# A change to a kernel

A Trainium2 kernel in raw Bass. Each change is traced through the code before it is run; then its result is given, and at the end why.

## The inputs

From the reference program:

~~~python
kernel_name = 'mk_seq_postln_d1_jaxref_r4_6ea101'
~~~

The reference program's inputs, by name, type and shape:

~~~text
L0_attn_u: float32 [1, 4096, 512]
L0_attn_W_in: float32 [512, 2320]
L0_attn_conv_w: float32 [4, 1280]
L0_attn_conv_b: float32 [1280]
L0_attn_dt_bias: float32 [16]
L0_attn_A_log: float32 [16]
L0_attn_D: float32 [16]
L0_attn_norm_scale: float32 [1024]
L0_attn_W_out: float32 [1024, 512]
L0_ffn_W_up: float32 [2048, 512]
L0_ffn_b_up: float32 [2048]
L0_ffn_W_down: float32 [256, 2048]
L0_ffn_b_down: float32 [256]
L0_ffn_W_q: float32 [1024, 256]
L0_ffn_keys: float32 [8, 64, 2, 64]
L0_ffn_down_embed: float32 [4096, 256]
L0_ffn_up_embed: float32 [4096, 512]
~~~

## The kernel

This version passes the check below. Parts that the changes do not touch are left out, as marked.

~~~python
from contextlib import ExitStack
import numpy as np
import concourse.bass as bass
from concourse import mybir
F32 = mybir.dt.float32
U32 = mybir.dt.uint32
ALU = mybir.AluOpType
ACT = mybir.ActivationFunctionType
AX = mybir.AxisListType
P = 128
T = 4096
D = 512
DI = 1024
NS = 128
NH = 16
HD = 64
TAPS = 4
CONV = DI + 2 * NS
DPROJ = 2 * DI + 2 * NS + NH
DC = 2048
DP = 256
EH = 8
TOP = 8
NK = 64
HALF = 64
NE = NK * NK
ROW = DP + D
NT = T // P
KD = D // P
KC = CONV // P
KX = DI // P
PARTS = 3
KU = DC // P
DMA_SCRATCH = 8192
KP = DP // P
RING = 13
PICKS = EH * TOP
NG = 2 * EH
DTB = 8
EPS = 1e-5
BANK = 512
BUFS = 4
GROUPS = ("DD", "PPPD", "DD", "DDD", "PPD", "DDD", "PD", "DDD", "PDDD", "DDD", "DDD", "PDDD", "PDD", "PPPD", "PP", "PD", "PPPPD", "D", "PDD", "PPPPD", "D", "DD")
NEW = 4
LAG = 2
NGRP = len(GROUPS)
FIRST = [sum(len(x) for x in GROUPS[:g]) for g in range(NGRP + 1)]
KINDS = "".join(GROUPS)
PE_ROWS = [k for k in range(PICKS) if KINDS[k] == "P"]
DVE_ROWS = [k for k in range(PICKS) if KINDS[k] == "D"]
NPR = len(PE_ROWS)
assert FIRST[NGRP] == PICKS and FIRST[NEW] < RING
def rows_of(g, kind):
    return [k for k in range(FIRST[g], FIRST[g + 1]) if KINDS[k] == kind]
def build(nc, uT, u, W_in, W_out, W_upT, W_downT, W_q, keysT, embed, consts, iota8, conv_w, conv_b,
          dt_bias, A_log, D_cols, norm_cols, b_up, b_down, out):
    with ExitStack() as ctx:
        def sb(name, shape, dt=F32):
            return ctx.enter_context(nc.sbuf_tensor(name, shape, dt))
        def sem(name):
            return ctx.enter_context(nc.semaphore(name))
# ... lines 62 to 67 left out
        ident, later, upto, ones = (cst[:, n, :] for n in range(4))
# ... lines 69 to 75 left out
        small = sb("small", [P, 3, NH])
        steps = sb("steps", [P, NT, NH])
# ... lines 78 to 82 left out
        h1 = sb("h1", [P, 2, BANK])
        xc = sb("xc", [P, KC, P])
        zs = sb("zs", [P, DI])
        cur = sb("cur", [P, 2, NH])
        decay = sb("decay", [P, 3, NH])
        seg = sb("seg", [P, NH, P])
        bcb = sb("bcb", [P, 2, P])
        xdt = sb("xdt", [P, DI])
        xdec = sb("xdec", [P, DI])
        state = sb("state", [P, DI])
        x1 = sb("x1", [P, D])
        st6 = sb("st6", [P, 6])
        mv = sb("mv", [P, 2])
        sm = sb("sm", [P, 8])
# ... lines 97 to 107 left out
        raised = sb("raised", [P, EH, TOP])
        coef = sb("coef", [P, PICKS])
        scaled = sb("scaled", [P, BUFS, D])
        turned = sb("turned", [P, D])
        st6b = sb("st6b", [P, 6])
        mvb = sb("mvb", [P, 2])
        smb = sb("smb", [P, 2])
        uT_v = ut[:, :].rearrange("p (k c) -> p k c", k=KD)
        prob_v = prob[:, :, :].rearrange("p n k -> p (n k)")
        ixy = v1[:, :, :].rearrange("p (b n) k -> p b (n k)", b=2)
# ... lines 118 to 122 left out
        u_tok = zs[:, D:DI]
        x1T = zs[:, 0:D].rearrange("p (k c) -> p k c", k=KD)
        hT = zs[:, D + DP:DI].rearrange("p (k c) -> p k c", k=KP)
        allsc = xdt[:, 0:BANK].rearrange("p (n c) -> p n c", n=EH)
        hot = xdt[:, :].rearrange("p (g k a) -> p g k a", g=NG, a=TOP)
        x1_new = xdt[:, 0:D]
        total, obuf = acc[:, 0, :], acc[:, 1, :]
        bank = [ctx.enter_context(nc.psum_tensor(f"bank{n}", [P, BANK], F32)) for n in range(8)]
        Z_BANKS, SEG_BANKS, XT_BANKS, MISC, YOFF_BANKS = (0, 2), (4, 1, 0, 2), (4, 1), 0, (2, 0)
        Y_BANKS, ST_BANKS, YT_BANKS, OP, XBC_BANKS = (6, 7), (4, 1), (2, 0), 6, (7, 2, 0)
        X1T, UP_BANKS, DOWN, HT, SIM_BANKS, SUM, BACK = 6, (4, 1, 7, 2), 6, 6, (7, 6), 5, 2
        running = bank[3]
        XR_BANKS = (4, 1, 4)
        stage = ring[:, :, :].rearrange("p a b -> p (a b)")
        WQ_END = NG * DP + NG * NK
# ... lines 138 to 150 left out
        out_done = sem("out_done")
# ... lines 152 to 160 left out
            sem(n) for n in ("hist_ok", "raw_ok", "tap_ok", "xc_ok", "z_ok", "am_ok", "e_ok", "dec_ok"))
        xr_mm, xr_ok, skip_ok = sem("xr_mm"), sem("xr_ok"), sem("skip_ok")
        h1_copied, h1_turned = sem("h1_copied"), sem("h1_turned")
        yT_ok, sq_ok, rms_ok, ln_ok, x1T_ok, h1_ok, hT_ok, exp_ok, hcur_ok, coef_ok, scaled_ok, turned_ok, ln2_ok, saved_ok = (
            sem(n) for n in ("yT_ok", "sq_ok", "rms_ok", "ln_ok", "x1T_ok", "h1_ok", "hT_ok", "exp_ok", "hcur_ok",
                             "coef_ok", "scaled_ok", "turned_ok", "ln2_ok", "saved_ok"))
        cur_ok, conv_ok, cbm_ok, xdt_ok, g_ok, xdec_ok, yoff_ok, y_half, y_ok, dcy_ok, st_ok, rr_ok, bn_ok, x1_ok, h_ok = (
            sem(n) for n in ("cur_ok", "conv_ok", "cbm_ok", "xdt_ok", "g_ok", "xdec_ok", "yoff_ok", "y_half", "y_ok",
                             "dcy_ok", "st_ok", "rr_ok", "bn_ok", "x1_ok", "h_ok"))
        top1_ok, found_ok, pair_ok, top2_ok, pick_ok, ixy_ok, idx_ok, soft_ok, dot_ok, row_used, sum_ok, r2_ok, o_ok = (
            sem(n) for n in ("top1_ok", "found_ok", "pair_ok", "top2_ok", "pick_ok", "ixy_ok", "idx_ok", "soft_ok", "dot_ok",
# ... lines 172 to 174 left out
        def _(sp):
            def load_u_block(b):
                sp.dma_start(u_stage[b % 2], uT[b * DTB:(b + 1) * DTB].rearrange("t p (k c) -> p t k c", k=KD))\
                    .then_inc(ublk_in[b % 2], 16)
            sp.dma_start(wq_stage, W_q.rearrange("(g n) c -> n g c", n=HALF)).then_inc(wq_in, 16)
            sp.dma_start(key_stage, keysT).then_inc(wq_in, 16)
            load_u_block(0)
            sp.dma_start(ut[:, :], uT[0]).then_inc(ut_in, 16)
            sp.wait_ge(keyw_mm, 4)
            sp.wait_ge(dt_mm, 2)
            load_u_block(1)
            for b in range(2, NT // DTB):
                sp.wait_ge(dt_mm, 2 * b - 2)
                load_u_block(b)
            sp.wait_ge(y_ok, 2)
            sp.dma_start(u_tok, u[0]).then_inc(utok_in, 16)
            def load_ut(i):
                sp.wait_ge(z_mm, 2 * i)
                sp.dma_start(ut[:, :], uT[bass.ds(i, 1)].rearrange("t p c -> p (t c)")).then_inc(ut_in, 16)
            def load_u(i):
                sp.wait_ge(y_ok, 2 * i + 2)
                sp.dma_start(u_tok, u[bass.ds(i, 1)].rearrange("t p c -> p (t c)")).then_inc(utok_in, 16)
            def store(t):
                sp.wait_ge(o_ok, t + 1)
                sp.dma_start(out[bass.ds(t, 1)].rearrange("t p c -> p (t c)"), obuf).then_inc(out_done, 16)
            load_ut(1)
            load_u(1)
            load_ut(2)
            for i in range(2, NT - 1):
                load_u(i)
                load_ut(i + 1)
                store(i - 2)
            load_u(NT - 1)
            store(NT - 3)
            store(NT - 2)
            store(NT - 1)
            sp.wait_ge(out_done, 16 * NT + 16)
        @block.gpsimd
        def _(pool):
            pool.memset(epsc[:, :], EPS).then_inc(zeroed, 1)
            pool.memset(smb[:, :], 0.0).then_inc(out_done, 16)
            pool.memset(state[:, :], 0.0).then_inc(zeroed, 1)
            pool.memset(raw[:, :, 0:TAPS - 1], 0.0).then_inc(zeroed, 1)
            def gathers(t, half, first):
                pool.wait_ge(idx_ok, t + 1)
                for k in range(PICKS):
                    j, of = (k - RING, t) if k >= RING else (max(range(k, PICKS, RING)), t - 1)
                    if k >= RING or not first:
                        if j in PE_ROWS:
                            pool.wait_ge(scaled_ok, NPR * of + PE_ROWS.index(j) + 1)
                        else:
                            pool.wait_ge(row_used, len(DVE_ROWS) * of + DVE_ROWS.index(j) + 1)
                    pool.indirect_dma_start(
                        out=ring[:, k % RING, :], out_offset=None, in_=embed,
                        in_offset=bass.IndirectOffsetOnAxis(ap=idx[:, half, k:k + 1], axis=0))\
                        .then_inc(row_in[k % RING], 16)
            gathers(0, 0, True)
            for j in range(0, (NT - 2) // 2):
                gathers(2 * j + 1, 1, False)
                gathers(2 * j + 2, 0, False)
            gathers(NT - 1, 1, False)
        @block.tensor
        def _(pe):
# ... lines 238 to 257 left out
            def turn_dt(b):
                pe.wait_ge(dt_copied, 2 * b + 2)
                for j in range(DTB):
                    at = dt_stage[j // (DTB // 2)]
                    col = j % (DTB // 2) * P
                    m = pe.transpose(bank[dt_banks[0]][:, j * NH:(j + 1) * NH], at[0:NH, col:col + P],
                                     ident[0:NH, 0:NH])
                m.then_inc(dt_turned, 1)
# ... lines 266 to 294 left out
            def z_proj(i, b):
                if b == 0:
                    pe.wait_ge(tap_ok, PARTS * (i + 1))
                for k in range(KD):
                    m = pe.matmul(bank[Z_BANKS[b]][:, :], uT_v[:, k, :], w_in[:, k, b * BANK:(b + 1) * BANK],
                                  start=(k == 0), stop=(k == KD - 1))
                m.then_inc(z_mm, 1)
            def step_sums(i, b):
                if b >= 2:
                    pe.wait_ge(z_ok, 2 * i + b - 1)
                pe.wait_ge(am_ok, 4 * i + b + 1)
                pe.matmul(bank[SEG_BANKS[b]][:, :], later, seg[:, 4 * b:4 * b + 4, :],
                          start=True, stop=True).then_inc(seg_mm, 1)
            def turn_x(i):
# ... lines 309 to 315 left out
                pe.wait_ge(e_ok, 4 * i + 3)
                pe.transpose(bank[MISC][:, 0:P], xc[:, KX, :], ident)
                pe.matmul(bank[MISC][:, P:2 * P], xc[:, KX, :], xc[:, KX + 1, :], start=True, stop=True)
                pe.matmul(bank[MISC][:, 2 * P:2 * P + NH], upto, cur[:, 1, :], start=True, stop=True)
                pe.matmul(bank[MISC][:, 2 * P + NH:2 * P + 2 * NH], later, cur[:, 1, :], start=True, stop=True)
                pe.matmul(bank[MISC][:, 3 * P:3 * P + NH], ones, cur[:, 1, :], start=True, stop=True)\
                    .then_inc(cb_mm, 1)
            def y_off(i, first):
                if first:
                    pe.wait_ge(zeroed, 3)
                else:
                    pe.wait_ge(st_ok, 2 * i)
                pe.wait_ge(e_ok, 4 * i + 4)
                for b in range(2):
                    if b == 1:
                        pe.wait_ge(dec_ok, 4 * i + 4)
                    m = pe.matmul(bank[YOFF_BANKS[b]][:, :], xc[:, KX + 1, :], state[:, b * BANK:(b + 1) * BANK],
                                  start=True, stop=True)
                m.then_inc(yoff_mm, 1)
# ... lines 335 to 352 left out
            def state_in(i):
                pe.wait_ge(dec_ok, 4 * i + 4)
                for b in range(2):
                    pe.wait_ge(xdec_ok, 2 * i + b + 1)
                    pe.matmul(bank[ST_BANKS[b]][:, :], btok, xdec[:, b * BANK:(b + 1) * BANK],
                              start=True, stop=True).then_inc(st_mm, 1)
            def turn_y(i):
                pe.wait_ge(y_ok, 2 * i + 2)
                for c in range(KX):
                    m = pe.transpose(bank[YT_BANKS[c // 4]][:, (c % 4) * P:(c % 4 + 1) * P], y[:, c * P:(c + 1) * P],
                                     ident)
                    if c % 4 == 3:
                        m.then_inc(yT_mm, 1)
            def out_proj(i, first, b):
                if first and b == 0:
                    pe.wait_ge(const_made, KX)
                pe.wait_ge(yT_ok, 2 * i + b + 1)
                for c in range(4 * b, 4 * b + 4):
                    m = pe.matmul(bank[OP][:, :], yT[:, c * P:(c + 1) * P], w_out[:, c, :],
                                  start=(c == 0), stop=(c == KX - 1))
                if b == 1:
                    m.then_inc(op_mm, 1)
            def turn_x1(i):
                pe.wait_ge(x1_ok, i + 1)
                for k in range(KD):
                    m = pe.transpose(bank[X1T][:, k * P:(k + 1) * P], x1_new[:, k * P:(k + 1) * P], ident)
                m.then_inc(x1T_mm, 1)
            def up_proj(i, b, first, ahead):
                if b == 0:
                    if first:
                        pe.wait_ge(w_up_in, 16)
                    pe.wait_ge(x1T_ok, i + 1)
                if b < 2:
                    pe.wait_ge(st_ok, 2 * i + b + 1)
                elif ahead:
                    pe.wait_ge(tap_ok, PARTS * (i + 1) + b - 1)
                for k in range(KD):
                    m = pe.matmul(bank[UP_BANKS[b]][:, :], x1T[:, k, :], w_up[:, k, b * BANK:(b + 1) * BANK],
                                  start=(k == 0), stop=(k == KD - 1))
                m.then_inc(h1_mm, 1)
            def turn_up(i, b):
                pe.wait_ge(h1_copied, 4 * i + b + 1)
                for c in range(4):
                    m = pe.transpose(bank[UP_BANKS[b]][:, c * P:(c + 1) * P], h1[:, b % 2, c * P:(c + 1) * P], ident)
                m.then_inc(h1_turned, 1)
# ... lines 398 to 407 left out
            def turn_h(i, ahead):
                pe.wait_ge(h_ok, i + 1)
                for c in range(KP):
                    m = pe.transpose(bank[HT][:, c * P:(c + 1) * P], h[:, c * P:(c + 1) * P], ident)
                m.then_inc(hT_mm, 1)
            def key_scores(i, b):
                if b == 0:
                    pe.wait_ge(hT_ok, i + 1)
                for c in range(KP):
                    m = pe.matmul(bank[SIM_BANKS[b]][:, :], hT[:, c, :], w_key[:, c, b * BANK:(b + 1) * BANK],
                                  start=(c == 0), stop=(c == KP - 1))
                m.then_inc(sim_mm, 1)
# ... lines 420 to 430 left out
            def turn_back(t):
                pe.wait_ge(turned_ok, t + 1)
                for c in range(KD):
                    m = pe.transpose(bank[BACK][:, c * P:(c + 1) * P], turned[:, c * P:(c + 1) * P], ident)
                m.then_inc(back_mm, 1)
            def tile(i, first, ahead):
                def old(*which):
                    for g in which:
                        if not first:
                            weighted(i - 1, g, False)
                def new(*which):
                    for g in which:
                        weighted(i, g, first)
# ... lines 444 to 534 left out
        def _(act):
# ... lines 536 to 549 left out
            def copy_dt(b):
                for half in range(2):
                    act.wait_ge(dt_mm, 2 * b + half + 1)
                    act.activation(dt_stage[half][0:NH, :], bank[dt_banks[half]][0:NH, :], ACT.Copy).then_inc(dt_copied, 1)
            def soft_parts(n):
                act.wait_ge(dt_raw, 1 if n == 0 else NT // DTB)
                act.activation(soft_buf[n][0].rearrange("p (t c) -> p t c", c=NH), steps[:, soft_tiles[n], :], ACT.Abs)\
                    .then_inc(dt_act, 1)
                act.wait_ge(dt_act, 2 * n + 1)
                act.activation(soft_buf[n][0], soft_buf[n][0], ACT.Exp, scale=-1.0).then_inc(dt_act, 1)
# ... lines 560 to 565 left out
            def coefs(t, g):
                if g == 0:
                    act.wait_ge(soft_ok, 4 * t + 4)
                act.wait_ge(dot_ok, NGRP * t + g + 1)
                for k in range(FIRST[g], FIRST[g + 1]):
                    m = act.activation(coef[:, k:k + 1], prob_v[:, k:k + 1], ACT.Silu, scale=zp[:, k:k + 1])
                m.then_inc(coef_ok, 1)
                mine = rows_of(g, "P")
                if mine:
                    act.wait_ge(coef_ok, NGRP * t + g + 1)
                for k in mine:
                    n = NPR * t + PE_ROWS.index(k)
                    if n >= BUFS:
                        act.wait_ge(row_pe, n - BUFS + 1)
                    act.activation(scaled[:, n % BUFS, :], ring[:, k % RING, DP:ROW], ACT.Copy, scale=coef[:, k:k + 1])\
                        .then_inc(scaled_ok, 1)
            def sum_out(t):
                act.wait_ge(row_pe, NPR * (t + 1))
                if t > 0:
                    act.wait_ge(back_mm, t)
                act.activation(turned[:, :], bank[SUM][:, :], ACT.Copy).then_inc(turned_ok, 1)
            def xbc_copy(i, part):
                if part == 0 and i > 0:
                    act.wait_ge(y_mm, i)
                act.wait_ge(xr_mm, 3 * i + part + 1)
                n = min(4, KC - 4 * part)
                act.activation(seg[:, 4 * part:4 * part + n, :],
                               bank[XR_BANKS[part]][:, 0:n * P].rearrange("p (a c) -> p a c", a=n), ACT.Copy)\
                    .then_inc(xr_ok, 1)
# ... lines 595 to 607 left out
            def conv_silu(i):
                act.wait_ge(conv_ok, PARTS * 3 * (i + 1))
                act.activation(xc[:, :, :], xc[:, :, :], ACT.Silu).then_inc(xc_ok, 1)
                act.activation(raw[:, :, 0:TAPS - 1], raw[:, :, P:P + TAPS - 1], ACT.Copy).then_inc(hist_ok, 1)
            def skip_term(i):
                act.wait_ge(xc_ok, i + 1)
                act.wait_ge(hist_ok, i + 1)
                for c in range(KX):
                    m = act.activation(xskip[:, c, :], xc[:, c, :], ACT.Copy, scale=dcol[:, c:c + 1])
                m.then_inc(skip_ok, 1)
            def masked_steps(i, which, first):
                act.wait_ge(cur_ok, 2 * i + 2)
                if not first:
                    act.wait_ge(hp_mm, i)
                for hh in which:
                    m = act.activation(seg[:, hh, :], upto, ACT.Copy, scale=cur[:, 1, hh:hh + 1])
                    if hh % 4 == 3:
                        m.then_inc(am_ok, 1)
            def gate(i, first, b):
                act.wait_ge(z_mm, 2 * i + b + 1)
                if b == 0 and not first:
                    act.wait_ge(sim_mm, 2 * i)
                act.activation(zs[:, b * BANK:(b + 1) * BANK], bank[Z_BANKS[b]][:, :], ACT.Silu).then_inc(z_ok, 1)
            def decays(i, first):
# ... lines 632 to 635 left out
                act.wait_ge(cb_mm, i + 1)
                act.activation(decay[:, 0, :], bank[MISC][:, 2 * P:2 * P + NH], ACT.Exp).then_inc(dec_ok, 1)
                act.activation(decay[:, 1, :], bank[MISC][:, 3 * P:3 * P + NH], ACT.Exp).then_inc(dec_ok, 1)
                act.activation(decay[:, 2, :], bank[MISC][:, 2 * P + NH:2 * P + 2 * NH], ACT.Exp).then_inc(dec_ok, 1)
# ... lines 640 to 644 left out
            def end_decay(i, which):
                act.wait_ge(xdt_ok, 2 * i + 2)
                act.wait_ge(dec_ok, 4 * i + 3)
                for hh in which:
                    m = act.activation(xdec[:, hh * HD:(hh + 1) * HD], xdt[:, hh * HD:(hh + 1) * HD], ACT.Copy,
                                       scale=decay[:, 2, hh:hh + 1])
                m.then_inc(xdec_ok, 1)
            def state_decay(i, which):
                act.wait_ge(yoff_mm, i + 1)
                act.wait_ge(dec_ok, 4 * i + 2)
                for hh in which:
                    m = act.activation(state[:, hh * HD:(hh + 1) * HD], state[:, hh * HD:(hh + 1) * HD], ACT.Copy,
                                       scale=decay[:, 1, hh:hh + 1])
                m.then_inc(dcy_ok, 1)
            def turn_y(i):
                for b in range(2):
                    act.wait_ge(yT_mm, 2 * i + b + 1)
                    if b == 0:
                        act.wait_ge(st_mm, 2 * i + 2)
                    act.activation(yT[:, b * BANK:(b + 1) * BANK], bank[YT_BANKS[b]][:, :], ACT.Identity).then_inc(yT_ok, 1)
            def gated_squares(i):
                act.wait_ge(yT_mm, 2 * i + 2)
                act.activation(y[:, :], y[:, :], ACT.Square, accum_out=sm[:, 0:1]).then_inc(sq_ok, 1)
            def gated_rms(i):
                act.wait_ge(sq_ok, i + 1)
                act.activation(sm[:, 1:2], sm[:, 0:1], ACT.Sqrt, scale=1.0 / DI, bias=epsc[:, :]).then_inc(rms_ok, 1)
            def deviation(i):
                act.wait_ge(bn_ok, 4 * i + 3)
                act.activation(sm[:, 3:4], mv[:, 1:2], ACT.Sqrt, bias=epsc[:, :]).then_inc(ln_ok, 1)
            def turn_x1(i):
                act.wait_ge(x1T_mm, i + 1)
                act.activation(x1T, bank[X1T][:, :].rearrange("p (a c) -> p a c", a=KD), ACT.Copy).then_inc(x1T_ok, 1)
            def up_copy(i, b):
                act.wait_ge(h1_mm, 4 * i + b + 1)
                if 4 * i + b >= 2:
                    act.wait_ge(h1_turned, 4 * i + b - 1)
                act.activation(h1[:, b % 2, :], bank[UP_BANKS[b]][:, :], ACT.Copy).then_inc(h1_copied, 1)
            def up_silu(i, b):
                act.wait_ge(h1_turned, 4 * i + b + 1)
                for c in range(4 * b, 4 * b + 4):
                    m = act.activation(h1T[:, c, :], bank[UP_BANKS[b]][:, (c % 4) * P:(c % 4 + 1) * P], ACT.Silu,
                                       bias=bup[:, c:c + 1])
                m.then_inc(h1_ok, 1)
            def turn_h(i):
                act.wait_ge(hT_mm, i + 1)
                act.activation(hT, bank[HT][:, 0:DP].rearrange("p (a c) -> p a c", a=KP), ACT.Copy).then_inc(hT_ok, 1)
            def soft_exp(i):
                act.wait_ge(soft_ok, 4 * i + 1)
                act.activation(raised[:, :, :], raised[:, :, :], ACT.Exp).then_inc(exp_ok, 1)
            def back_sqrt(t):
                act.wait_ge(sum_ok, 3 * t + 3)
                act.activation(smb[:, 0:1], mvb[:, 1:2], ACT.Sqrt, bias=epsc[:, :]).then_inc(ln2_ok, 1)
            def hand_over(i, first):
                act.wait_ge(h_ok, i + 1)
                if not first:
                    act.wait_ge(dot_ok, NGRP * i)
                act.activation(hcur[:, :], h[:, :], ACT.Copy).then_inc(hcur_ok, 1)
            def save_x1(i, first):
                act.wait_ge(x1_ok, i + 1)
                if not first:
                    act.wait_ge(row_used, len(DVE_ROWS) * i - len(DVE_ROWS) + 1)
                act.activation(x1[:, :], x1_new, ACT.Copy).then_inc(saved_ok, 1)
            def tile(i, first, ahead):
                def old(*which):
                    for g in which:
                        if not first:
                            coefs(i - 1, g)
                def new(*which):
                    for g in which:
                        coefs(i, g)
# ... lines 715 to 726 left out
                up_copy(i, 0)
                old(8)
                up_silu(i, 0)
                save_x1(i, first)
                up_copy(i, 1)
                up_silu(i, 1)
                up_copy(i, 2)
# ... lines 734 to 782 left out
                new(3)
                if ahead:
                    deviation(i + 1)
            for b in range(3):
                xbc_copy(0, b)
            for b in range(3):
                inputs(0, b)
# ... lines 790 to 805 left out
            deviation(0)
            copy_dt(3)
            soft_parts(1)
            tile(0, True, True)
            for i in range(1, NT - 1):
                tile(i, False, True)
            tile(NT - 1, False, False)
            for g in range(NEW, NGRP):
                coefs(NT - 1, g)
            sum_out(NT - 1)
            back_sqrt(NT - 1)
        @block.vector
        def _(dve):
            for c in range(2 * KP):
                dve.wait_ge(keyw_mm, c + 1)
# ... lines 821 to 823 left out
            def raw_dt(b):
                dve.wait_ge(dt_turned, b + 1)
                dve.tensor_tensor(steps[:, b * DTB:(b + 1) * DTB, :],
                                  bank[dt_banks[0]][:, 0:DTB * NH].rearrange("p (t n) -> p t n", n=NH),
                                  small[:, 0:1, :].to_broadcast([P, DTB, NH]), ALU.add).then_inc(dt_raw, 1)
            def softplus(n):
                e, p, r = soft_buf[n]
                x = steps[:, soft_tiles[n], :].rearrange("p a b -> p (a b)")
                at = 16 * n
                dve.wait_ge(dt_act, 2 * n + 2)
                dve.tensor_scalar(r, e, 2.0, None, ALU.add).then_inc(dt_dve, 1)
                dve.wait_ge(dt_dve, at + 1)
                dve.reciprocal(r, r).then_inc(dt_dve, 1)
                dve.wait_ge(dt_dve, at + 2)
                dve.tensor_tensor(r, e, r, ALU.mult).then_inc(dt_dve, 1)
                dve.wait_ge(dt_dve, at + 3)
                dve.tensor_tensor(e, r, r, ALU.mult).then_inc(dt_dve, 1)
                dve.wait_ge(dt_dve, at + 4)
                dve.tensor_scalar(p, e, 1.0 / 17, None, ALU.mult).then_inc(dt_dve, 1)
                for m, odd in enumerate((15, 13, 11, 9, 7, 5, 3)):
                    dve.wait_ge(dt_dve, at + 5 + m)
                    dve.scalar_tensor_tensor(out=p, in0=p, scalar=1.0 / odd, in1=e, op0=ALU.add, op1=ALU.mult)\
                        .then_inc(dt_dve, 1)
                dve.wait_ge(dt_dve, at + 12)
                dve.scalar_tensor_tensor(out=p, in0=p, scalar=1.0, in1=r, op0=ALU.add, op1=ALU.mult)\
                    .then_inc(dt_dve, 1)
                dve.tensor_scalar(x, x, 0.0, 0.5, ALU.max, ALU.mult).then_inc(dt_dve, 1)
                dve.wait_ge(dt_dve, at + 14)
                dve.tensor_tensor(p, p, x, ALU.add).then_inc(dt_dve, 1)
                dve.wait_ge(dt_dve, at + 15)
                dve.tensor_scalar(x, p, 2.0, None, ALU.mult).then_inc(dt_dve, 1)
                dve.wait_ge(dt_dve, at + 16)
            raw_dt(0)
            softplus(0)
            dve.wait_ge(expa_made, 1)
            dve.wait_ge(zeroed, 3)
            def heads(ap):
                return ap.rearrange("p (n c) -> p n c", c=HD)
            def time_steps(i):
                dt_i = steps[:, bass.ds(i, 1), :]
                dve.tensor_scalar(cur[:, 0:1, :], dt_i, 1.0, None, ALU.mult).then_inc(cur_ok, 1)
                dve.scalar_tensor_tensor(out=cur[:, 1:2, :], in0=dt_i, scalar=-1.0, in1=small[:, 2:3, :],
                                         op0=ALU.mult, op1=ALU.mult).then_inc(cur_ok, 1)
            def convolve(i, j, part):
                if j == 0:
                    dve.wait_ge(tap_ok, PARTS * i + part + 1)
                else:
                    dve.wait_ge(conv_ok, PARTS * (3 * i + j - 1) + part + 1)
                for c in range(4 * part, min(4 * part + 4, KC)):
                    m = dve.scalar_tensor_tensor(out=xc[:, c, :], in0=raw[:, c, j:j + P], scalar=taps[:, c, j:j + 1],
                                                 in1=xc[:, c, :], op0=ALU.mult, op1=ALU.add)
                m.then_inc(conv_ok, 1)
            def scaled_x(i):
                for b in range(2):
                    dve.wait_ge(xT_mm, 2 * i + b + 1)
                    dve.tensor_tensor(heads(xdt[:, b * BANK:(b + 1) * BANK]), heads(bank[XT_BANKS[b]][:, :]),
                                      cur[:, 0, 8 * b:8 * b + 8].unsqueeze(2).to_broadcast([P, 8, HD]),
                                      ALU.mult).then_inc(xdt_ok, 1)
            def masked_products(i):
                dve.wait_ge(dec_ok, 4 * i + 4)
                dve.tensor_tensor(cbm, cbm, upto, ALU.mult).then_inc(cbm_ok, 1)
                dve.wait_ge(e_ok, 4 * i + 4)
                dve.wait_ge(cbm_ok, i + 1)
                dve.tensor_tensor(seg[:, :, :], seg[:, :, :], cbm.unsqueeze(1).to_broadcast([P, NH, P]),
                                  ALU.mult).then_inc(g_ok, 1)
            def scan_out(i, b):
                dve.wait_ge(yoff_mm, i + 1)
                dve.wait_ge(xdec_ok, 2 * i + 2)
                dve.wait_ge(y_mm, i + 1)
                half = slice(b * BANK, (b + 1) * BANK)
                dve.tensor_tensor(heads(y[:, half]), heads(bank[YOFF_BANKS[b]][:, :]),
                                  decay[:, 0, 8 * b:8 * b + 8].unsqueeze(2).to_broadcast([P, 8, HD]),
                                  ALU.mult).then_inc(yoff_ok, 1)
            def scan_add(i, b):
                half = slice(b * BANK, (b + 1) * BANK)
                dve.wait_ge(yoff_ok, 2 * i + b + 1)
                dve.tensor_tensor(y[:, half], y[:, half], bank[Y_BANKS[b]][:, :], ALU.add).then_inc(y_half, 1)
            def scan_gate(i, b):
                half = slice(b * BANK, (b + 1) * BANK)
                dve.wait_ge(z_ok, 2 * i + 2)
                dve.wait_ge(y_half, 2 * i + b + 1)
                dve.tensor_tensor(y[:, half], y[:, half], zs[:, half], ALU.mult).then_inc(y_ok, 1)
            def new_state(i):
                dve.wait_ge(dcy_ok, 2 * i + 2)
                for b in range(2):
                    dve.wait_ge(st_mm, 2 * i + b + 1)
                    dve.tensor_tensor(state[:, b * BANK:(b + 1) * BANK], state[:, b * BANK:(b + 1) * BANK],
                                      bank[ST_BANKS[b]][:, :], ALU.add).then_inc(st_ok, 1)
            def residual(i):
                dve.wait_ge(rms_ok, i + 1)
                dve.reciprocal(sm[:, 2:3], sm[:, 1:2]).then_inc(rr_ok, 1)
                dve.wait_ge(rr_ok, i + 1)
                dve.wait_ge(op_mm, i + 1)
                dve.wait_ge(utok_in, 16 * i + 16)
                dve.scalar_tensor_tensor(out=x1_new, in0=bank[OP][:, :], scalar=sm[:, 2:3], in1=u_tok,
                                         op0=ALU.mult, op1=ALU.add).then_inc(bn_ok, 1)
                dve.wait_ge(bn_ok, 4 * i + 1)
                dve.bn_stats(st6[:, :], x1_new).then_inc(bn_ok, 1)
                dve.wait_ge(bn_ok, 4 * i + 2)
                dve.bn_aggr(mv[:, :], st6[:, :]).then_inc(bn_ok, 1)
            def norm1(i):
                dve.wait_ge(ln_ok, i + 1)
                dve.reciprocal(sm[:, 4:5], sm[:, 3:4]).then_inc(bn_ok, 1)
                dve.wait_ge(bn_ok, 4 * i + 4)
                dve.tensor_scalar(x1_new, x1_new, mv[:, 0:1], sm[:, 4:5], ALU.subtract, ALU.mult).then_inc(x1_ok, 1)
            def private(i, first):
                dve.wait_ge(hp_mm, i + 1)
                if not first:
                    dve.wait_ge(hcur_ok, i)
                dve.tensor_tensor(h[:, :], bank[DOWN][:, 0:DP], bdown[:, :], ALU.add).then_inc(h_ok, 1)
            def top_half(i, b):
                dve.wait_ge(sim_mm, 2 * i + b + 1)
                for g in range(8 * b, 8 * b + 8):
                    m = dve.max(out=v1[:, g, :], in_=bank[SIM_BANKS[b]][:, (g % 8) * NK:(g % 8 + 1) * NK])
                m.then_inc(top1_ok, 1)
            def find_half(i, b):
                dve.wait_ge(top1_ok, 2 * i + b + 1)
                for g in range(8 * b, 8 * b + 8):
                    m = dve.max_index(i1[:, g, :], v1[:, g, :], bank[SIM_BANKS[b]][:, (g % 8) * NK:(g % 8 + 1) * NK])
                m.then_inc(found_ok, 1)
            def pair_sums(i):
                dve.wait_ge(top1_ok, 2 * i + 2)
                dve.wait_ge(saved_ok, i + 1)
                dve.tensor_tensor(allsc.rearrange("p n (a b) -> p n a b", a=TOP),
                                  v1[:, 0:EH, :].unsqueeze(3).to_broadcast([P, EH, TOP, TOP]),
                                  v1[:, EH:NG, :].unsqueeze(2).to_broadcast([P, EH, TOP, TOP]), ALU.add).then_inc(pair_ok, 1)
            def top_pairs(i):
                dve.wait_ge(pair_ok, i + 1)
                for n in range(EH):
                    m = dve.max(out=v2[:, n, :], in_=allsc[:, n, :])
                m.then_inc(top2_ok, 1)
            def shifted(i):
                dve.wait_ge(top2_ok, 4 * i + 1)
                dve.tensor_tensor(raised[:, :, :], v2[:, :, :], v2[:, :, 0:1].to_broadcast([P, EH, TOP]), ALU.subtract)\
                    .then_inc(soft_ok, 1)
            def find_pairs(i):
                dve.wait_ge(top2_ok, 4 * i + 1)
                for n in range(EH):
                    m = dve.max_index(pk[:, n, :], v2[:, n, :], allsc[:, n, :])
                m.then_inc(top2_ok, 1)
            def places(i):
                dve.wait_ge(top2_ok, 4 * i + 2)
                dve.tensor_scalar(place[:, 1, :, :], pk[:, :, :], TOP - 1, None, ALU.bitwise_and).then_inc(top2_ok, 1)
                dve.wait_ge(top2_ok, 4 * i + 3)
                dve.tensor_scalar(pk[:, :, :], pk[:, :, :], 3, None, ALU.logical_shift_right).then_inc(top2_ok, 1)
            def picked(i):
                dve.wait_ge(found_ok, 2 * i + 2)
                dve.wait_ge(top2_ok, 4 * i + 4)
                for n in range(TOP):
                    dve.scalar_tensor_tensor(out=hot[:, :, :, n], in0=place[:, :, :, :].rearrange("p b n k -> p (b n) k"),
                                             scalar=float(n), in1=i1[:, :, n:n + 1].to_broadcast([P, NG, TOP]),
                                             op0=ALU.is_equal, op1=ALU.mult).then_inc(pick_ok, 1)
            def numbers(i):
                dve.wait_ge(pick_ok, TOP * (i + 1))
                dve.tensor_reduce(ixy[:, :, :], hot.rearrange("p (b n) k a -> p b (n k) a", b=2), AX.X, ALU.add).then_inc(ixy_ok, 1)
                dve.wait_ge(ixy_ok, i + 1)
                dve.scalar_tensor_tensor(out=idx[:, bass.ds(i % 2, 1), :], in0=ixy[:, 0:1, :], scalar=float(NK), in1=ixy[:, 1:2, :],
                                         op0=ALU.mult, op1=ALU.add).then_inc(idx_ok, 1)
            def softmax(i, first):
# ... lines 983 to 989 left out
                dve.tensor_tensor(prob[:, :, :], raised[:, :, :], psm[:, 1, :].unsqueeze(2).to_broadcast([P, EH, TOP]),
                                  ALU.mult).then_inc(soft_ok, 1)
            def uses(k):
                return len(range(k % RING, PICKS, RING))
            def dot(t, k, last):
                dve.wait_ge(row_in[k % RING], 16 * (uses(k) * t + k // RING + 1))
                m = dve.scalar_tensor_tensor(out=ring[:, k % RING, 0:DP], in0=ring[:, k % RING, 0:DP], scalar=1.0,
                                             in1=hcur[:, :], op0=ALU.mult, op1=ALU.mult, accum_out=zp[:, k:k + 1])
                if last:
                    m.then_inc(dot_ok, 1)
            def weigh(t, k, first):
                n = DVE_ROWS.index(k)
                if n == 0:
                    dve.wait_ge(saved_ok, t + 1)
                if n > 0 or not first:
                    dve.wait_ge(row_used, len(DVE_ROWS) * t + n)
                if n == len(DVE_ROWS) - 1 and not first:
                    dve.wait_ge(o_ok, t)
                dve.scalar_tensor_tensor(out=total if n == len(DVE_ROWS) - 1 else running[:, :],
                                         in0=ring[:, k % RING, DP:ROW], scalar=coef[:, k:k + 1],
                                         in1=x1[:, :] if n == 0 else running[:, :],
                                         op0=ALU.mult, op1=ALU.add).then_inc(row_used, 1)
            def weigh_all(t, g, first):
                for n in range(g - LAG + 1, g + 1):
                    mine = rows_of(n, "D")
                    if mine:
                        dve.wait_ge(coef_ok, NGRP * t + n + 1)
                    for k in mine:
                        weigh(t, k, first)
            def group(t, g, first):
# ... lines 1020 to 1024 left out
                for n in range(max(len(mine), len(late))):
                    if n < len(mine):
                        dot(t, mine[n], n == len(mine) - 1)
                    if n < len(late):
                        if n == 0:
                            dve.wait_ge(coef_ok, NGRP * t + g - LAG + 1)
                        weigh(t, late[n], first)
            def back_sum(t):
                dve.wait_ge(row_used, len(DVE_ROWS) * (t + 1))
                dve.wait_ge(back_mm, t + 1)
                dve.tensor_tensor(total, total, bank[BACK][:, :], ALU.add).then_inc(sum_ok, 1)
                dve.wait_ge(sum_ok, 3 * t + 1)
                dve.bn_stats(st6b[:, :], total).then_inc(sum_ok, 1)
                dve.wait_ge(sum_ok, 3 * t + 2)
                dve.bn_aggr(mvb[:, :], st6b[:, :]).then_inc(sum_ok, 1)
            def back_norm(t):
                dve.wait_ge(ln2_ok, t + 1)
                dve.reciprocal(smb[:, 1:2], smb[:, 0:1]).then_inc(r2_ok, 1)
                dve.wait_ge(r2_ok, t + 1)
                dve.wait_ge(out_done, 16 * t + 16)
                dve.tensor_scalar(obuf, total, mvb[:, 0:1], smb[:, 1:2], ALU.subtract, ALU.mult)\
                    .then_inc(o_ok, 1)
            def tile(i, first, ahead):
                def old(*which):
                    for g in which:
                        if not first:
                            group(i - 1, g, False)
                def new(*which):
                    for g in which:
                        group(i, g, first)
# ... lines 1055 to 1058 left out
                if ahead:
                    convolve(i + 1, 0, 1)
                    convolve(i + 1, 0, 2)
                    time_steps(i + 1)
                old(8)
                if ahead:
                    convolve(i + 1, 1, 0)
# ... lines 1066 to 1117 left out
                    back_norm(i - 1)
                if ahead:
                    norm1(i + 1)
            time_steps(0)
            for j in range(TAPS - 1):
                for part in range(PARTS):
                    convolve(0, j, part)
# ... lines 1125 to 1137 left out
            norm1(0)
            raw_dt(3)
            softplus(1)
            tile(0, True, True)
            for i in range(1, NT - 1):
                tile(i, False, True)
            tile(NT - 1, False, False)
# ... lines 1145 to 1149 left out
def kernel(L0_attn_u, L0_attn_W_in, L0_attn_conv_w, L0_attn_conv_b, L0_attn_dt_bias, L0_attn_A_log, L0_attn_D,
# ... lines 1151 to 1154 left out
    def a(x):
        return np.asarray(x)
    def c(x):
        return np.ascontiguousarray(x)
    def rows(x):
        return c(np.broadcast_to(a(x)[None, :], (P, x.shape[0])))
    def cols(x, n):
        return c(a(x).reshape(n, P).T)
# ... lines 1163 to 1188 left out
    args = [nc.dram_tensor(n, x.shape, mybir.dt.from_np(x.dtype), kind="ExternalInput").ap() for n, x in arrays.items()]
    args.append(nc.dram_tensor("out", (NT, P, D), F32, kind="ExternalOutput").ap())
# ... lines 1191 to 1194 left out
~~~

## The check

Each version is built for the chip and then run in the instruction-level simulator with its race detector on. The run must end, and the outputs must be finite and agree with the reference within bounds. A version can fail by a data race, a semaphore race, a deadlock, NaN or inf, wrong values, a read of memory that it has not written, or a refusal by the build. The simulator fills memory that was never written with NaN and refuses most reads of bytes that still belong to an earlier tile.

## Change 1, to the kernel above

~~~diff
--- before.py
+++ after.py
@@ -83,7 +83,7 @@
         h1 = sb("h1", [P, 2, BANK])
         xc = sb("xc", [P, KC, P])
         zs = sb("zs", [P, DI])
-        cur = sb("cur", [P, 2, NH])
+        decs = sb("decs", [P, NT, NH])
         decay = sb("decay", [P, 3, NH])
         seg = sb("seg", [P, NH, P])
         bcb = sb("bcb", [P, 2, P])
@@ -108,10 +108,9 @@
         raised = sb("raised", [P, EH, TOP])
         coef = sb("coef", [P, PICKS])
         scaled = sb("scaled", [P, BUFS, D])
-        turned = sb("turned", [P, D])
         st6b = sb("st6b", [P, 6])
         mvb = sb("mvb", [P, 2])
-        smb = sb("smb", [P, 2])
+        smb = sb("smb", [P, 3])
         uT_v = ut[:, :].rearrange("p (k c) -> p k c", k=KD)
         prob_v = prob[:, :, :].rearrange("p n k -> p (n k)")
         ixy = v1[:, :, :].rearrange("p (b n) k -> p b (n k)", b=2)
@@ -125,7 +124,8 @@
         hT = zs[:, D + DP:DI].rearrange("p (k c) -> p k c", k=KP)
         allsc = xdt[:, 0:BANK].rearrange("p (n c) -> p n c", n=EH)
         hot = xdt[:, :].rearrange("p (g k a) -> p g k a", g=NG, a=TOP)
-        x1_new = xdt[:, 0:D]
+        turned = h1[:, 0, :]
+        x1_raw = xdt[:, 0:D]
         total, obuf = acc[:, 0, :], acc[:, 1, :]
         bank = [ctx.enter_context(nc.psum_tensor(f"bank{n}", [P, BANK], F32)) for n in range(8)]
         Z_BANKS, SEG_BANKS, XT_BANKS, MISC, YOFF_BANKS = (0, 2), (4, 1, 0, 2), (4, 1), 0, (2, 0)
@@ -161,11 +161,11 @@
             sem(n) for n in ("hist_ok", "raw_ok", "tap_ok", "xc_ok", "z_ok", "am_ok", "e_ok", "dec_ok"))
         xr_mm, xr_ok, skip_ok = sem("xr_mm"), sem("xr_ok"), sem("skip_ok")
         h1_copied, h1_turned = sem("h1_copied"), sem("h1_turned")
-        yT_ok, sq_ok, rms_ok, ln_ok, x1T_ok, h1_ok, hT_ok, exp_ok, hcur_ok, coef_ok, scaled_ok, turned_ok, ln2_ok, saved_ok = (
+        yT_ok, sq_ok, rms_ok, ln_ok, x1T_ok, h1_ok, hT_ok, exp_ok, hcur_ok, coef_ok, scaled_ok, turned_ok, ln2_ok = (
             sem(n) for n in ("yT_ok", "sq_ok", "rms_ok", "ln_ok", "x1T_ok", "h1_ok", "hT_ok", "exp_ok", "hcur_ok",
-                             "coef_ok", "scaled_ok", "turned_ok", "ln2_ok", "saved_ok"))
-        cur_ok, conv_ok, cbm_ok, xdt_ok, g_ok, xdec_ok, yoff_ok, y_half, y_ok, dcy_ok, st_ok, rr_ok, bn_ok, x1_ok, h_ok = (
-            sem(n) for n in ("cur_ok", "conv_ok", "cbm_ok", "xdt_ok", "g_ok", "xdec_ok", "yoff_ok", "y_half", "y_ok",
+                             "coef_ok", "scaled_ok", "turned_ok", "ln2_ok"))
+        decs_ok, conv_ok, cbm_ok, xdt_ok, g_ok, xdec_ok, yoff_ok, y_half, y_ok, dcy_ok, st_ok, rr_ok, bn_ok, x1_ok, h_ok = (
+            sem(n) for n in ("decs_ok", "conv_ok", "cbm_ok", "xdt_ok", "g_ok", "xdec_ok", "yoff_ok", "y_half", "y_ok",
                              "dcy_ok", "st_ok", "rr_ok", "bn_ok", "x1_ok", "h_ok"))
         top1_ok, found_ok, pair_ok, top2_ok, pick_ok, ixy_ok, idx_ok, soft_ok, dot_ok, row_used, sum_ok, r2_ok, o_ok = (
             sem(n) for n in ("top1_ok", "found_ok", "pair_ok", "top2_ok", "pick_ok", "ixy_ok", "idx_ok", "soft_ok", "dot_ok",
@@ -316,9 +316,9 @@
                 pe.wait_ge(e_ok, 4 * i + 3)
                 pe.transpose(bank[MISC][:, 0:P], xc[:, KX, :], ident)
                 pe.matmul(bank[MISC][:, P:2 * P], xc[:, KX, :], xc[:, KX + 1, :], start=True, stop=True)
-                pe.matmul(bank[MISC][:, 2 * P:2 * P + NH], upto, cur[:, 1, :], start=True, stop=True)
-                pe.matmul(bank[MISC][:, 2 * P + NH:2 * P + 2 * NH], later, cur[:, 1, :], start=True, stop=True)
-                pe.matmul(bank[MISC][:, 3 * P:3 * P + NH], ones, cur[:, 1, :], start=True, stop=True)\
+                pe.matmul(bank[MISC][:, 2 * P:2 * P + NH], upto, decs[:, i, :], start=True, stop=True)
+                pe.matmul(bank[MISC][:, 2 * P + NH:2 * P + 2 * NH], later, decs[:, i, :], start=True, stop=True)
+                pe.matmul(bank[MISC][:, 3 * P:3 * P + NH], ones, decs[:, i, :], start=True, stop=True)\
                     .then_inc(cb_mm, 1)
             def y_off(i, first):
                 if first:
@@ -375,7 +375,7 @@
             def turn_x1(i):
                 pe.wait_ge(x1_ok, i + 1)
                 for k in range(KD):
-                    m = pe.transpose(bank[X1T][:, k * P:(k + 1) * P], x1_new[:, k * P:(k + 1) * P], ident)
+                    m = pe.transpose(bank[X1T][:, k * P:(k + 1) * P], x1[:, k * P:(k + 1) * P], ident)
                 m.then_inc(x1T_mm, 1)
             def up_proj(i, b, first, ahead):
                 if b == 0:
@@ -583,7 +583,7 @@
                 act.wait_ge(row_pe, NPR * (t + 1))
                 if t > 0:
                     act.wait_ge(back_mm, t)
-                act.activation(turned[:, :], bank[SUM][:, :], ACT.Copy).then_inc(turned_ok, 1)
+                act.activation(turned, bank[SUM][:, :], ACT.Copy).then_inc(turned_ok, 1)
             def xbc_copy(i, part):
                 if part == 0 and i > 0:
                     act.wait_ge(y_mm, i)
@@ -616,11 +616,11 @@
                     m = act.activation(xskip[:, c, :], xc[:, c, :], ACT.Copy, scale=dcol[:, c:c + 1])
                 m.then_inc(skip_ok, 1)
             def masked_steps(i, which, first):
-                act.wait_ge(cur_ok, 2 * i + 2)
+                act.wait_ge(decs_ok, 1 if i < DTB else 2)
                 if not first:
                     act.wait_ge(hp_mm, i)
                 for hh in which:
-                    m = act.activation(seg[:, hh, :], upto, ACT.Copy, scale=cur[:, 1, hh:hh + 1])
+                    m = act.activation(seg[:, hh, :], upto, ACT.Copy, scale=decs[:, i, hh:hh + 1])
                     if hh % 4 == 3:
                         m.then_inc(am_ok, 1)
             def gate(i, first, b):
@@ -669,7 +669,7 @@
                 act.wait_ge(sq_ok, i + 1)
                 act.activation(sm[:, 1:2], sm[:, 0:1], ACT.Sqrt, scale=1.0 / DI, bias=epsc[:, :]).then_inc(rms_ok, 1)
             def deviation(i):
-                act.wait_ge(bn_ok, 4 * i + 3)
+                act.wait_ge(bn_ok, 5 * i + 3)
                 act.activation(sm[:, 3:4], mv[:, 1:2], ACT.Sqrt, bias=epsc[:, :]).then_inc(ln_ok, 1)
             def turn_x1(i):
                 act.wait_ge(x1T_mm, i + 1)
@@ -699,11 +699,15 @@
                 if not first:
                     act.wait_ge(dot_ok, NGRP * i)
                 act.activation(hcur[:, :], h[:, :], ACT.Copy).then_inc(hcur_ok, 1)
-            def save_x1(i, first):
-                act.wait_ge(x1_ok, i + 1)
-                if not first:
-                    act.wait_ge(row_used, len(DVE_ROWS) * i - len(DVE_ROWS) + 1)
-                act.activation(x1[:, :], x1_new, ACT.Copy).then_inc(saved_ok, 1)
+            def x1_norm(i):
+                act.wait_ge(bn_ok, 5 * i + 5)
+                if i > 0:
+                    act.wait_ge(row_used, len(DVE_ROWS) * (i - 1) + 1)
+                act.activation(x1[:, :], x1_raw, ACT.Identity, bias=sm[:, 5:6], scale=sm[:, 4:5]).then_inc(x1_ok, 1)
+            def out_norm(t):
+                act.wait_ge(r2_ok, 2 * t + 2)
+                act.wait_ge(out_done, 16 * t + 16)
+                act.activation(obuf, total, ACT.Identity, bias=smb[:, 2:3], scale=smb[:, 1:2]).then_inc(o_ok, 1)
             def tile(i, first, ahead):
                 def old(*which):
                     for g in which:
@@ -727,7 +731,8 @@
                 up_copy(i, 0)
                 old(8)
                 up_silu(i, 0)
-                save_x1(i, first)
+                if not first:
+                    out_norm(i - 1)
                 up_copy(i, 1)
                 up_silu(i, 1)
                 up_copy(i, 2)
@@ -783,6 +788,7 @@
                 new(3)
                 if ahead:
                     deviation(i + 1)
+                    x1_norm(i + 1)
             for b in range(3):
                 xbc_copy(0, b)
             for b in range(3):
@@ -806,6 +812,7 @@
             deviation(0)
             copy_dt(3)
             soft_parts(1)
+            x1_norm(0)
             tile(0, True, True)
             for i in range(1, NT - 1):
                 tile(i, False, True)
@@ -814,6 +821,7 @@
                 coefs(NT - 1, g)
             sum_out(NT - 1)
             back_sqrt(NT - 1)
+            out_norm(NT - 1)
         @block.vector
         def _(dve):
             for c in range(2 * KP):
@@ -853,17 +861,19 @@
                 dve.wait_ge(dt_dve, at + 15)
                 dve.tensor_scalar(x, p, 2.0, None, ALU.mult).then_inc(dt_dve, 1)
                 dve.wait_ge(dt_dve, at + 16)
+            def step_decays(n):
+                tiles = slice(0, DTB) if n == 0 else slice(DTB, NT)
+                count = DTB if n == 0 else NT - DTB
+                dve.scalar_tensor_tensor(out=decs[:, tiles, :], in0=steps[:, tiles, :], scalar=-1.0,
+                                         in1=small[:, 2:3, :].to_broadcast([P, count, NH]),
+                                         op0=ALU.mult, op1=ALU.mult).then_inc(decs_ok, 1)
             raw_dt(0)
             softplus(0)
             dve.wait_ge(expa_made, 1)
+            step_decays(0)
             dve.wait_ge(zeroed, 3)
             def heads(ap):
                 return ap.rearrange("p (n c) -> p n c", c=HD)
-            def time_steps(i):
-                dt_i = steps[:, bass.ds(i, 1), :]
-                dve.tensor_scalar(cur[:, 0:1, :], dt_i, 1.0, None, ALU.mult).then_inc(cur_ok, 1)
-                dve.scalar_tensor_tensor(out=cur[:, 1:2, :], in0=dt_i, scalar=-1.0, in1=small[:, 2:3, :],
-                                         op0=ALU.mult, op1=ALU.mult).then_inc(cur_ok, 1)
             def convolve(i, j, part):
                 if j == 0:
                     dve.wait_ge(tap_ok, PARTS * i + part + 1)
@@ -877,7 +887,7 @@
                 for b in range(2):
                     dve.wait_ge(xT_mm, 2 * i + b + 1)
                     dve.tensor_tensor(heads(xdt[:, b * BANK:(b + 1) * BANK]), heads(bank[XT_BANKS[b]][:, :]),
-                                      cur[:, 0, 8 * b:8 * b + 8].unsqueeze(2).to_broadcast([P, 8, HD]),
+                                      steps[:, i, 8 * b:8 * b + 8].unsqueeze(2).to_broadcast([P, 8, HD]),
                                       ALU.mult).then_inc(xdt_ok, 1)
             def masked_products(i):
                 dve.wait_ge(dec_ok, 4 * i + 4)
@@ -915,17 +925,18 @@
                 dve.wait_ge(rr_ok, i + 1)
                 dve.wait_ge(op_mm, i + 1)
                 dve.wait_ge(utok_in, 16 * i + 16)
-                dve.scalar_tensor_tensor(out=x1_new, in0=bank[OP][:, :], scalar=sm[:, 2:3], in1=u_tok,
+                dve.scalar_tensor_tensor(out=x1_raw, in0=bank[OP][:, :], scalar=sm[:, 2:3], in1=u_tok,
                                          op0=ALU.mult, op1=ALU.add).then_inc(bn_ok, 1)
-                dve.wait_ge(bn_ok, 4 * i + 1)
-                dve.bn_stats(st6[:, :], x1_new).then_inc(bn_ok, 1)
-                dve.wait_ge(bn_ok, 4 * i + 2)
+                dve.wait_ge(bn_ok, 5 * i + 1)
+                dve.bn_stats(st6[:, :], x1_raw).then_inc(bn_ok, 1)
+                dve.wait_ge(bn_ok, 5 * i + 2)
                 dve.bn_aggr(mv[:, :], st6[:, :]).then_inc(bn_ok, 1)
             def norm1(i):
                 dve.wait_ge(ln_ok, i + 1)
                 dve.reciprocal(sm[:, 4:5], sm[:, 3:4]).then_inc(bn_ok, 1)
-                dve.wait_ge(bn_ok, 4 * i + 4)
-                dve.tensor_scalar(x1_new, x1_new, mv[:, 0:1], sm[:, 4:5], ALU.subtract, ALU.mult).then_inc(x1_ok, 1)
+                dve.wait_ge(bn_ok, 5 * i + 4)
+                dve.scalar_tensor_tensor(out=sm[:, 5:6], in0=mv[:, 0:1], scalar=-1.0, in1=sm[:, 4:5], op0=ALU.mult, op1=ALU.mult)\
+                    .then_inc(bn_ok, 1)
             def private(i, first):
                 dve.wait_ge(hp_mm, i + 1)
                 if not first:
@@ -943,7 +954,7 @@
                 m.then_inc(found_ok, 1)
             def pair_sums(i):
                 dve.wait_ge(top1_ok, 2 * i + 2)
-                dve.wait_ge(saved_ok, i + 1)
+                dve.wait_ge(x1_ok, i + 1)
                 dve.tensor_tensor(allsc.rearrange("p n (a b) -> p n a b", a=TOP),
                                   v1[:, 0:EH, :].unsqueeze(3).to_broadcast([P, EH, TOP, TOP]),
                                   v1[:, EH:NG, :].unsqueeze(2).to_broadcast([P, EH, TOP, TOP]), ALU.add).then_inc(pair_ok, 1)
@@ -1000,7 +1011,7 @@
             def weigh(t, k, first):
                 n = DVE_ROWS.index(k)
                 if n == 0:
-                    dve.wait_ge(saved_ok, t + 1)
+                    dve.wait_ge(x1_ok, t + 1)
                 if n > 0 or not first:
                     dve.wait_ge(row_used, len(DVE_ROWS) * t + n)
                 if n == len(DVE_ROWS) - 1 and not first:
@@ -1040,10 +1051,9 @@
             def back_norm(t):
                 dve.wait_ge(ln2_ok, t + 1)
                 dve.reciprocal(smb[:, 1:2], smb[:, 0:1]).then_inc(r2_ok, 1)
-                dve.wait_ge(r2_ok, t + 1)
-                dve.wait_ge(out_done, 16 * t + 16)
-                dve.tensor_scalar(obuf, total, mvb[:, 0:1], smb[:, 1:2], ALU.subtract, ALU.mult)\
-                    .then_inc(o_ok, 1)
+                dve.wait_ge(r2_ok, 2 * t + 1)
+                dve.scalar_tensor_tensor(out=smb[:, 2:3], in0=mvb[:, 0:1], scalar=-1.0, in1=smb[:, 1:2], op0=ALU.mult, op1=ALU.mult)\
+                    .then_inc(r2_ok, 1)
             def tile(i, first, ahead):
                 def old(*which):
                     for g in which:
@@ -1059,7 +1069,6 @@
                 if ahead:
                     convolve(i + 1, 0, 1)
                     convolve(i + 1, 0, 2)
-                    time_steps(i + 1)
                 old(8)
                 if ahead:
                     convolve(i + 1, 1, 0)
@@ -1118,7 +1127,6 @@
                     back_norm(i - 1)
                 if ahead:
                     norm1(i + 1)
-            time_steps(0)
             for j in range(TAPS - 1):
                 for part in range(PARTS):
                     convolve(0, j, part)
@@ -1138,6 +1146,7 @@
             norm1(0)
             raw_dt(3)
             softplus(1)
+            step_decays(1)
             tile(0, True, True)
             for i in range(1, NT - 1):
                 tile(i, False, True)
~~~

### Trace

1. Hunks in order.
- `cur` [P,2,NH] is replaced by `decs` [P,NT,NH].
- `turned` loses its own buffer and becomes `h1[:, 0, :]`; `smb` grows to 3 columns; `x1_new` is renamed `x1_raw` (same bytes of `xdt`).
- Semaphores: `saved_ok` is removed and `cur_ok` becomes `decs_ok`.
- PE: the step-sum matmuls read `decs[:, i, :]`, and `turn_x1` transposes `x1` instead of the `xdt` half.
- ACT: `sum_out` writes the new `turned`; `masked_steps` waits on `decs_ok`; `deviation` counts `bn_ok` by 5. `save_x1` is replaced by `x1_norm`, and `out_norm` is new. In `tile`, `out_norm(i - 1)` stands where `save_x1` stood, and `x1_norm(i + 1)` follows `deviation(i + 1)`. `x1_norm(0)` and `out_norm(NT - 1)` are added outside the tiles.
- DVE: `step_decays` is added and `time_steps` removed; `scaled_x` reads `steps`. `residual` and `norm1` use five `bn_ok` counts. `pair_sums` and `weigh` wait on `x1_ok`. `back_norm` now makes `smb[:, 1:2]` and `smb[:, 2:3]`, with two `r2_ok` increments.

2. `decs`: are the bytes written before they are read? `step_decays(0)` writes tiles 0..7 after `softplus(0)`, whose last line waits `dt_dve` at 16, and after `dve.wait_ge(expa_made, 1)`. `step_decays(1)` writes tiles 8..31 after `softplus(1)`. `masked_steps` waits `decs_ok` 1 for i < 8 and 2 otherwise; both increments come from DVE in order. The PE matmuls come after `e_ok` 4i+3; the lines of `decays` that raise it are partly left out, as is the top of `turn_x`. For `scaled_x`, `steps` is written on DVE itself, with completion waited for inside `softplus`. Shapes [P,8,NH] and [P,24,NH] match the broadcast of `small[:, 2:3, :]`. Nothing fails here in the printed lines.

3. Space: `decs` takes 32*16*4 = 2048 bytes against 128 for `cur`; `turned` gives back 2048 and `smb` adds 4. The net change is -124 bytes per partition, so no space fault arises from this.

4. `bn_ok`: per tile there are three increments in `residual` and two in `norm1`, so five. Tile 0 gives 1, 2, 3 in `residual`, 4 after the reciprocal and 5 after the product. `deviation(0)` waits 3, `norm1(0)` waits 4 and `x1_norm(0)` waits 5. For tile 7: 38, 39, 40. The counts agree.

5. Startup: can `x1_norm(0)` block? ACT runs `deviation(0)`, `copy_dt(3)`, `soft_parts(1)`, `x1_norm(0)`. DVE runs `norm1(0)`, `raw_dt(3)`, `softplus(1)`. `norm1(0)` needs only `ln_ok` 1 from `deviation(0)`. `soft_parts(1)` waits `dt_raw` for four blocks, which `raw_dt(3)` completes without needing `x1_norm`. So `bn_ok` reaches 5 and `x1_norm(0)` runs. The operands are SBUF with [P,1] bias and scale, which ACTIVATE accepts by the Trainium skill's page "ScalarE: Activation LUTs".

6. `x1` reuse: `x1_norm(i+1)` overwrites `x1`, read by `weigh(i, first row)` and by the PE transposes. It waits `row_used` len(DVE_ROWS)*i + 1, the completion of that first weigh; the PE reads are covered because ACT `turn_x1(i)` waits `x1T_mm` i+1 before the up copies of tile i. `pair_sums` overwrites `x1_raw` only after `x1_ok` i+1. These accesses are ordered.

7. `out_norm`: when can its wait be met? In tile 1 the printed ACT order is `up_copy(1, 0)`, `old(8)` = `coefs(0, 8)`, `up_silu(1, 0)`, `out_norm(0)`, `up_copy(1, 1)`. These lines are contiguous in the file, with only the change's replacement in them. `out_norm(0)` starts with `act.wait_ge(r2_ok, 2 * t + 2)`, so `r2_ok` >= 2. Only `back_norm(0)` on DVE raises `r2_ok`, and it begins with `dve.wait_ge(ln2_ok, t + 1)`, so `ln2_ok` >= 1. That is raised only by ACT's own `back_sqrt(0)`.

8. Has ACT issued `back_sqrt(0)` by then? `back_sqrt(0)` waits `sum_ok` >= 3, from `back_sum(0)`, which waits `row_used` for all DVE rows of tile 0 and `back_mm` >= 1. `back_mm` comes from PE `turn_back(0)`, which waits `turned_ok` 1, raised by ACT `sum_out(0)`, which waits `row_pe` NPR for tile 0. Group 8 is "PDDD": its P row gets its scaled data from `coefs(0, 8)`, and its D rows get their `coef` columns there too. So neither `sum_out(0)` nor `back_sqrt(0)` can complete if it stands before `old(8)` on ACT. Nothing between `old(8)` and `out_norm(0)` issues them.

9. Do the left-out lines of `tile` offer an escape? They lie before `up_copy(i, 0)` or after `up_copy(i, 2)`. If `back_sqrt(0)` were in the earlier part, ACT would block there, waiting on rows that `coefs(0, 8)` has yet to scale. If it is in the later part, it is behind `out_norm(0)` on the same engine. The Trainium skill's PSUM page states that ScalarE's queue is strict FIFO, so ACT cannot pass `out_norm(0)`. Beyond that, groups 9 to 21 of tile 0 also remain: the closing loop `for g in range(NEW, NGRP): coefs(NT - 1, g)` shows ascending order, and those groups include P and D rows as well.

10. Might the first trip be skipped? `if not first` skips tile 0 only; tile 1 is called with `first=False`. After the stall, DVE waits on `coef_ok` or on ACT's products, PE waits on `h1_copied`, and SP waits on `o_ok`. No other engine raises `ln2_ok`. The DVE call `back_norm(i - 1)` stands near the end of its tile, after `old(8)`, consistent with `r2_ok` coming late. The cycle is ACT `out_norm(0)` → `r2_ok` → DVE `back_norm(0)` → `ln2_ok` → ACT `back_sqrt(0)`, queued behind `out_norm(0)`.

11. `turned` on `h1[:, 0, :]`: does `up_copy` with even b wait for the PE transposes that read `turned`? Its printed waits are `h1_mm` and `h1_turned`, with no `back_mm`. Where `sum_out(i - 1)` stands is in left-out lines, so an order by other waits cannot be settled. It does not matter for the first failure: `sum_out(0)` cannot complete before ACT stops in tile 1.

12. Weighing: the `decs`, `bn_ok` and `x1` changes hold on the printed lines. The `turned` aliasing is open but lies past the stall. The wait in `out_norm(0)` cannot be met on any schedule, because its producer depends on work behind it on ACT or on rows scaled immediately before it. The forecast is a hang in tile 1.

Verdict before the run: it deadlocks (chance of passing: 3 in 100).

### Result

The version deadlocked.

~~~text
DeadlockException: Deadlock detected!
simulate(): machine quiescent with 40 timeline(s) still parked — deadlock:
  core 0 I-19436: parked on SemWait { wait: SyncWait { sync_type: semaphore, id: 206, ant_name: Some("r2_ok"), wait_mode: sem_ge_imm, wait_value: Some(2), wait_reg: None }, receive_overhead_ns: 4 }
  core 0 I-30159: parked on SemWait { wait: SyncWait { sync_type: semaphore, id: 176, ant_name: Some("coef_ok"), wait_mode: sem_ge_imm, wait_value: Some(10), wait_reg: None }, receive_overhead_ns: 11 }
  core 0 I-406: parked on SemWait { wait: SyncWait { sync_type: semaphore, id: 204, ant_name: Some("row_used"), wait_mode: sem_ge_imm, wait_value: Some(20), wait_reg: None }, receive_overhead_ns: 8 }
  core 0 I-72: parked on SemWait { wait: SyncWait { sync_type: semaphore, id: 188, ant_name: Some("y_ok"), wait_mode: sem_ge_imm, wait_value: Some(6), wait_reg: None }, receive_overhead_ns: 0 }
  core 0 I-8996: parked on SemWait { wait: SyncWait { sync_type: semaphore, id: 165, ant_name: Some("h1_copied"), wait_mode: sem_ge_imm, wait_value: Some(6), wait_reg: None }, receive_overhead_ns: 29 }
[cut]
~~~

## Trying a fix

Steps 7 to 10 found it: `r2_ok` 2 is `out_norm(0)` in ACT's tile 1; `coef_ok` 10 is DVE waiting for group 9's coefficients, `h1_copied` 6 PE's `turn_up(1, 1)`. The call must follow `back_sqrt(i - 1)`; the tile's end is a printed place behind it.

~~~diff
--- before.py
+++ after.py
@@ -732,6 +732,4 @@
                 old(8)
                 up_silu(i, 0)
-                if not first:
-                    out_norm(i - 1)
                 up_copy(i, 1)
                 up_silu(i, 1)
@@ -790,4 +788,6 @@
                     deviation(i + 1)
                     x1_norm(i + 1)
+                if not first:
+                    out_norm(i - 1)
             for b in range(3):
                 xbc_copy(0, b)
~~~

At the tile's end ACT has issued `back_sqrt(i - 1)`, so DVE's `back_norm` can raise `r2_ok`. The last `weigh` of tile i waits for `o_ok` i in tile i + 1, after this call; `store(i - 2)` gives the `out_done` count. Open risks are `turned` on `h1` and the early `x1_norm(0)`, whose neighbours are partly left out. They weigh little against a likely pass. Chance of passing: 83 in 100.

The patched version passed the check.

The run confirms that the moved wait can be met in all tiles; the patched version was not run on a chip. That ACT has issued `back_sqrt(i - 1)` by the tile's end was inferred past left-out lines. The patch cures the fault and keeps the normalisation on ACT. It places the call behind `x1_norm(i + 1)`. Ahead of `deviation(i + 1)` is another printed place, which no run tested.

## Why change 1 failed

The deciding rule is the code's wait order together with the Trainium skill's PSUM page, which states that the ScalarE queue is strict FIFO. A wait there cannot be met by work queued behind it.

Before the change, DVE's `back_norm` did the normalisation itself at the end of its tile, and ACT had no such wait.

A chip would hang too (not run).

The trace in hindsight. The verdict before the run was right, and steps 7 to 9 decided it. Step 10 is false where it says "SP waits on `o_ok`": the printed wait is `y_ok` 6, which is `load_u(2)`, issued before `store(0)`.

Step 9's ascending order of groups was an inference from the closing loop; `coef_ok` 10 confirms that group 9 was still missing. The place of ACT's `turn_x1` in the tile, which step 6 uses, is not printed, but its order follows from printed waits: `up_copy(i, 0)` waits for `h1_mm`, and PE's `up_proj(i, 0)`, which raises it, waits for `x1T_ok` i + 1. The doubt in step 11 about `turned` on `h1[:, 0, :]` is not settled by the hang; the patched version keeps that aliasing, and its simulator run reported no race.

To carry over. When work moves to another engine's in-order queue, follow each new wait back to its producer and check that no link in that chain is issued later on the same queue, taking the first trip with real numbers.
